# A change to a kernel

A Trainium2 kernel in raw Bass. Each change is traced through the code before it is run; then its result is given, and at the end why.

## The inputs

From the reference program:

~~~python
kernel_name = 'mk_macaron_d2_jaxref_r8_6a3c23'
~~~

The reference program's inputs, by name, type and shape:

~~~text
L0_attn_hidden_states: float32 [1, 1024, 512]
L0_attn_Wq: float32 [512, 4096]
L0_attn_bq: float32 [4096]
L0_attn_Wk: float32 [512, 4096]
L0_attn_bk: float32 [4096]
L0_attn_Wv: float32 [512, 4096]
L0_attn_bv: float32 [4096]
L0_attn_Wo: float32 [4096, 512]
L0_attn_bo: float32 [512]
L0_attn_gq: float32 [4096]
L0_attn_gk: float32 [4096]
L0_ffn_w12: float32 [1024, 512]
L0_ffn_b12: float32 [1024]
L0_ffn_w3: float32 [512, 512]
L0_ffn_b3: float32 [512]
L1_attn_Wq: float32 [4096, 512]
L1_attn_bq: float32 [4096]
L1_attn_Wk: float32 [1024, 512]
L1_attn_bk: float32 [1024]
L1_attn_Wv: float32 [1024, 512]
L1_attn_bv: float32 [1024]
L1_attn_Wo: float32 [512, 4096]
L1_attn_M: float32 [8, 128, 128]
L1_attn_z: float32 [8, 128]
L1_ffn_w_gate: float32 [1376, 512]
L1_ffn_w_up: float32 [1376, 512]
L1_ffn_w_down: float32 [512, 1376]
~~~

## The kernel

This version passes the check below. Parts that the changes do not touch are left out, as marked.

~~~python
from contextlib import ExitStack
import concourse.bass as bass
from concourse import mybir
F32 = mybir.dt.float32
F32R = mybir.dt.float32r
ALU = mybir.AluOpType
ACT = mybir.ActivationFunctionType
AX = mybir.AxisListType
P = 128
TOK = 1024
DM = 512
NT = TOK // P
KB = DM // P
HALF = 512
NH = TOK // HALF
CHUNK = 1024
LN_EPS = 1e-5
RMS_EPS = 1e-6
HEADS = 32
# ... lines 20 to 26 left out
IB = (INTER + P - 1) // P
QSCALE = 128.0
ROUND = float(2 ** 23)
KVH = 8
REP = HEADS // KVH
# ... lines 32 to 34 left out
def wait(eng, sem, value):
    if isinstance(value, int) and value <= 0:
        return
    eng.wait_ge(sem, value)
class Core:
    def __init__(self, nc, ctx):
        self.nc = nc
        self.sems = []
# ... lines 43 to 49 stand in the diff
        self.ps = [ctx.enter_context(nc.psum_tensor(f"ps{i}", [P, 2 * HALF], F32)) for i in range(4)]
    def open_attention(self, ctx):
        nc = self.nc
        self.rms = ctx.enter_context(nc.sbuf_tensor("rms", [P, TOK + NT], F32))
        self.cols = {n: ctx.enter_context(nc.sbuf_tensor(f"col_{n}", [P, HEADS], F32))
                     for n in ("bq", "bk", "bv", "gq", "gk")}
    def semaphore(self, ctx, name):
        s = ctx.enter_context(self.nc.semaphore(name))
# ... lines 58 to 72 left out
    def bank(self, b):
        return self.ps[b // 2][:, (b % 2) * HALF:(b % 2 + 1) * HALF]
class Chunk:
    def __init__(self, nc, ctx, name, n=CHUNK, raw=True):
# ... lines 77 to 82 left out
class Prefetch:
# ... lines 84 to 88 left out
    def high(self, act):
        act.wait_ge(self.s_in, 16)
        self.nc.scalar.activation(self.first.hi[:, :self.n], self.first.raw[:, :self.n], ACT.Copy)\
            .then_inc(self.s_hi, 1)
    def low(self, pool):
        pool.wait_ge(self.s_hi, 1)
        self.nc.gpsimd.tensor_tensor(self.first.lo[:, :self.n], self.first.raw[:, :self.n],
                                     self.first.hi[:, :self.n], ALU.subtract).then_inc(self.s_lo, 1)
class LayerNormBuffers:
    def __init__(self, nc, ctx):
        def sb(name, shape, dt=F32):
            return ctx.enter_context(nc.sbuf_tensor(f"ln_{name}", shape, dt))
        self.stats = sb("stats", [P, NT, 6])
        self.meanvar = sb("meanvar", [P, NT, 2])
        self.var, self.sd, self.r0, self.corr, self.rstd = (sb(n, [P, NT]) for n in ("var", "sd", "r0", "corr", "rstd"))
        self.xn = sb("xn", [P, 2, DM])
        self.hi = sb("xT_hi", [P, KB, TOK], F32R)
        self.lo = sb("xT_lo", [P, KB, TOK], F32R)
class LayerNorm:
    STEPS = NT + 3
    def __init__(self, core, ctx, tag, banks):
        self.core, self.nc, self.banks, b = core, core.nc, banks, core.ln
        self.stats, self.meanvar, self.var, self.sd, self.r0, self.corr, self.rstd, self.xn, self.hi, self.lo = (
# ... lines 112 to 155 stand in the diff
            self.nc.scalar.activation(self.sd[:, k:k + 1], self.var[:, k:k + 1], ACT.Sqrt).then_inc(self.s_sd, 1)
        t = k - 2
        if 0 <= t < NT:
            act.wait_ge(self.s_T, t + 1)
            self.nc.scalar.activation(self.hi[:, :, t * P:(t + 1) * P], self._psum(t), ACT.Copy)\
                .then_inc(self.s_hi, 1)
    def tensor(self, pe, k):
        t = k - 2
        if 0 <= t < NT:
            pe.wait_ge(self.s_xn, t + 1)
            wait(pe, self.s_lo, t - 1)
            for b in range(KB):
                last = self.nc.tensor.transpose(self._psum(t)[:, b, :], self.xn[:, t % 2, b * P:(b + 1) * P],
                                                self.core.ident[:])
            last.then_inc(self.s_T, 1)
def product(nc, out, pairs, start=True, stop=True):
    terms = []
    for (sh, sl), (mh, ml) in pairs:
        terms.append((sh, mh))
        if ml is not None:
            terms.append((sh, ml))
        if sl is not None:
# ... lines 178 to 181 left out
def setup_block(core, ins, following):
    nc = core.nc
    with ExitStack() as ctx:
        loaded = [core.semaphore(ctx, f"setup_loaded{t}") for t in range(NT)]
        made = core.semaphore(ctx, "setup_made")
        ln = LayerNorm(core, ctx, "setup", (0, 1))
        prefetch = Prefetch(core, ctx, "setup", following)
        block = core.open_block(ctx)
        @block.sync
        def _(sp):
            for t in range(NT):
                sp.dma_start(core.x[:, t, :], ins["x"][t * P:(t + 1) * P, :]).then_inc(loaded[t], 16)
                if t == 3:
                    prefetch.load(sp)
        @block.gpsimd
        def _(pool):
            nc.gpsimd.memset(core.ident[:], 0.0).then_inc(made, 1)
# ... lines 199 to 212 stand in the diff
            for k in range(ln.STEPS):
                ln.scalar(act, k)
                if k == 3:
                    prefetch.high(act)
        @block.tensor
        def _(pe):
            pe.wait_ge(made, 2)
            for k in range(ln.STEPS):
                ln.tensor(pe, k)
def ffn0_block(core, ins, tag, following):
    nc = core.nc
    x, xT = core.x, core.ln
    with ExitStack() as ctx:
        def sb(name, shape, dt=F32):
            return ctx.enter_context(nc.sbuf_tensor(f"{tag}_{name}", shape, dt))
        def sem(name):
            return core.semaphore(ctx, f"{tag}_{name}")
        ln = LayerNorm(core, ctx, tag, (6, 7))
        prefetch = Prefetch(core, ctx, tag, following)
# ... lines 232 to 236 left out
        sig = sb("sig", [P, 2, HALF])
# ... lines 238 to 246 left out
        biased, down_done, added = sem("biased"), sem("down_done"), sem("added")
# ... lines 248 to 252 left out
        def _(sp):
            sp.dma_start(w[1].raw[:], ins["w12"][1]).then_inc(w_in[1], 16)
            sp.dma_start(b12[:], ins["b12T"]).then_inc(bias_in, 16)
            sp.dma_start(b3[:], ins["b3"].partition_broadcast(P)).then_inc(b3_in, 16)
            for b in range(2, MB0):
                wait(sp, w_lo_done, b - 2)
                sp.dma_start(w[b % 2].raw[:], ins["w12"][b]).then_inc(w_in[b % 2], 16)
                if b == 2:
                    sp.dma_start(w3[:], ins["w3T"]).then_inc(w3_in, 16)
            sp.wait_ge(up_done, NH * (MB0 - 1))
            prefetch.load(sp)
        @block.gpsimd
        def _(pool):
            pool.wait_ge(b3_in, 16)
            nc.gpsimd.tensor_tensor(b3[:], b3[:], core.half[:].broadcast_to([P, DM]), ALU.mult).then_inc(biased, 1)
            pool.wait_ge(biased, 1)
            for u, (mb, th) in enumerate(units):
                nc.gpsimd.tensor_tensor(x[:, u, :], x[:, u, :], b3[:], ALU.add).then_inc(biased, 1)
                if u % NH == 0:
                    pool.wait_ge(w3_hi_done, mb + 1)
                    nc.gpsimd.tensor_tensor(w3_lo[:, mb, :], w3[:, mb, :], w3_hi[:, mb, :], ALU.subtract)\
                        .then_inc(w3_lo_done, 1)
                pool.wait_ge(h_hi_done, u + 1)
# ... lines 276 to 281 stand in the diff
            for u, (mb, th) in enumerate(units):
                x1, x2 = core.bank(2 * (u % 2)), core.bank(2 * (u % 2) + 1)
                if th == 0 and mb + 1 < MB0:
                    v.wait_ge(w_hi_done, mb + 1)
                    nxt = w[(mb + 1) % 2]
                    nc.vector.tensor_tensor(nxt.lo[:], nxt.raw[:], nxt.hi[:], ALU.subtract).then_inc(w_lo_done, 1)
                v.wait_ge(sig_done, u + 1)
                nc.vector.scalar_tensor_tensor(out=gated[:, u % 2, :], in0=x1, scalar=b12[:, mb:mb + 1],
                                               in1=sig[:, u % 2, :], op0=ALU.add, op1=ALU.mult)\
                    .then_inc(gated_done, 1)
                v.wait_ge(gated_done, u + 1)
                wait(v, h_lo_done, u - 1)
                nc.vector.scalar_tensor_tensor(out=h[:, u % 2, :], in0=x2, scalar=b12[:, MB0 + mb:MB0 + mb + 1],
# ... lines 295 to 300 stand in the diff
                    nc.vector.scalar_tensor_tensor(out=x[:, k, :], in0=core.bank(4 + k % 2), scalar=0.5,
                                                   in1=x[:, k, :], op0=ALU.mult, op1=ALU.add).then_inc(added, 1)
                    v.wait_ge(added, k + 1)
                ln.vector(v, k)
        @block.scalar
        def _(act):
            def w_split(b):
                act.wait_ge(w_in[b % 2], 16 * ((b + 1) // 2))
                wait(act, up_done, NH * (b - 1))
                nc.scalar.activation(w[b % 2].hi[:], w[b % 2].raw[:], ACT.Copy).then_inc(w_hi_done, 1)
            def split(u):
                mb, th = units[u]
                act.wait_ge(h_done, u + 1)
                nc.scalar.activation(h_hi[:, mb, tok(th)], h[:, u % 2, :], ACT.Copy).then_inc(h_hi_done, 1)
            act.wait_ge(bias_in, 16)
            for u, (mb, th) in enumerate(units):
# ... lines 317 to 322 left out
                if th == 0:
                    act.wait_ge(w3_in, 16)
                    nc.scalar.activation(w3_hi[:, mb, :], w3[:, mb, :], ACT.Copy).then_inc(w3_hi_done, 1)
# ... lines 326 to 332 left out
        def _(pe):
# ... lines 334 to 342 left out
            for k in range(ln.STEPS):
                if k < NT:
                    s = slice(k * P, (k + 1) * P)
                    down = [((h_hi[:, m, s], h_lo[:, m, s]), (w3_hi[:, m, :], w3_lo[:, m, :])) for m in range(MB0)]
                    th = k * P // HALF
                    pe.wait_ge(h_lo_done, NH * (MB0 - 2) + th + 1)
                    wait(pe, added, k - 1)
                    product(nc, core.bank(4 + k % 2), down[:-1], stop=False)
                    pe.wait_ge(h_lo_done, NH * (MB0 - 1) + th + 1)
                    product(nc, core.bank(4 + k % 2), down[-1:], start=False).then_inc(down_done, 1)
                ln.tensor(pe, k)
def qkv_block(core, ins, scratch):
    nc = core.nc
    with ExitStack() as ctx:
        def sb(name, shape, dt=F32):
            return ctx.enter_context(nc.sbuf_tensor(f"qkv_{name}", shape, dt))
        def sem(name):
            return core.semaphore(ctx, f"qkv_{name}")
        Q, K, V = range(3)
        UNITS = 8
        FIRST = CHUNK // DM
        xT = core.ln
        w = [sb(f"w{t}", [P, KB, HALF]) for t in range(3)]
        w_hi = [sb(f"w{t}_hi", [P, KB, HALF], F32R) for t in range(3)]
        w_lo = [sb(f"w{t}_lo", [P, KB, HALF], F32R) for t in range(3)]
# ... lines 368 to 373 stand in the diff
        w_in = [sem(f"w_in{t}") for t in range(3)]
        w_hi_done, w_lo_done, proj_done, res_done = (sem(n) for n in
                                                     ("w_hi_done", "w_lo_done", "proj_done", "res_done"))
# ... lines 377 to 380 left out
        weights = [ins["Wq"], ins["Wk"], ins["Wv"]]
# ... lines 382 to 390 left out
        def _(sp):
# ... lines 392 to 397 left out
            for n in core.cols:
                sp.dma_start(core.cols[n][:], ins[n]).then_inc(core.cols_in, 16)
            load(0, K)
            def body(g):
                for t in (Q, K, V):
# ... lines 403 to 406 left out
                    for u in range(UNITS):
                        sp.wait_ge(res_done, g * 24 + t * UNITS + u + 1)
# ... lines 409 to 421 left out
        def _(act):
            def split(n, t, g):
                act.wait_ge(w_in[t], (g + 1) * 16)
                wait(act, proj_done, (n - 2) * UNITS)
                nc.scalar.activation(w_hi[t][:], w[t][:], ACT.Copy).then_inc(w_hi_done, 1)
            split(0, Q, 0)
            def body(g):
                for t in (Q, K, V):
# ... lines 430 to 434 left out
                    for u in range(UNITS):
# ... lines 436 to 438 left out
                        act.wait_ge(res_done, n * UNITS + u + 1)
# ... lines 440 to 443 left out
            nc.scalar.activation(sd[:], ms[:], ACT.Sqrt).then_inc(sd_done, 1)
        @block.vector
        def _(v):
            def split(n, t):
                v.wait_ge(w_hi_done, n + 1)
                nc.vector.tensor_tensor(w_lo[t][:], w[t][:], w_hi[t][:], ALU.subtract).then_inc(w_lo_done, 1)
            split(0, Q)
            v.wait_ge(core.cols_in, 16 * len(core.cols))
            def body(g):
                for t in (Q, K, V):
# ... lines 454 to 456 left out
                    for u in range(UNITS):
                        v.wait_ge(proj_done, n * UNITS + u + 1)
                        wait(v, stored[u % 4], (g * 6 + t * 2 + u // 4) * 16)
                        wait(v, sq_done, g * 16 + max(min(t * UNITS + u - 3, 16), 0))
                        if t == V:
                            nc.vector.tensor_copy(res[u % 4][:], core.bank(u % 4)).then_inc(res_done, 1)
# ... lines 463 to 470 left out
            nc.vector.tensor_scalar(ms[:, TOK:TOK + NT], core.bank(6)[:, 0:NT], 1.0 / INNER, RMS_EPS,
                                    ALU.mult, ALU.add).then_inc(ms_done, 1)
            v.wait_ge(sd_done, 1)
            nc.vector.reciprocal(r0[:], sd[:]).then_inc(rms_done, 1)
            v.wait_ge(rms_done, 1)
            nc.vector.tensor_tensor(sd[:], ms[:], r0[:], ALU.mult).then_inc(rms_done, 1)
            v.wait_ge(rms_done, 2)
            nc.vector.tensor_tensor(sd[:], sd[:], r0[:], ALU.mult).then_inc(rms_done, 1)
            v.wait_ge(rms_done, 3)
            nc.vector.tensor_scalar(sd[:], sd[:], -0.5, 1.5, ALU.mult, ALU.add).then_inc(rms_done, 1)
            v.wait_ge(rms_done, 4)
            nc.vector.tensor_tensor(core.rms[:], r0[:], sd[:], ALU.mult).then_inc(rms_done, 1)
            v.wait_ge(rms_done, 5)
            nc.vector.tensor_scalar(core.rms[:, TOK:TOK + NT], core.rms[:, TOK:TOK + NT], float(HD) ** -0.5, None,
# ... lines 485 to 490 stand in the diff
            def body(g):
                for t in (Q, K):
                    for u in range(UNITS):
                        m = g * 16 + t * UNITS + u
                        pool.wait_ge(sq_done, m + 1)
                        pool.wait_ge(acc_done, m + 2)
                        part = acc[t][:, (u % 2) * HALF:(u % 2 + 1) * HALF]
                        nc.gpsimd.tensor_tensor(part, part, sq[:, u % 2, :], ALU.add).then_inc(acc_done, 1)
            groups(pool, body)
        @block.tensor
        def _(pe):
# ... lines 502 to 512 stand in the diff
                    n = g * 3 + t
                    start = isinstance(g, int) and g == 0 and t == Q
                    if not start:
                        pe.wait_ge(w_lo_done, n + 1)
                    for u in range(UNITS):
                        if start and u == FIRST * NH:
                            pe.wait_ge(w_lo_done, 1)
                        wait(pe, res_done, n * UNITS + u - 3)
                        if t == V:
                            s = slice(u * P, (u + 1) * P)
# ... lines 523 to 530 left out
                        product(nc, core.bank(u % 4), pairs).then_inc(proj_done, 1)
# ... lines 532 to 534 left out
def attention_block(core, ins, scratch, following):
# ... lines 536 to 539 left out
    STEPS = HEADS * NT
    with ExitStack() as ctx:
        def sb(name, shape, dt=F32):
            return ctx.enter_context(nc.sbuf_tensor(f"at_{name}", shape, dt))
        def sem(name):
            return core.semaphore(ctx, f"at_{name}")
# ... lines 546 to 566 left out
        s_wo, s_added, s_bo = sem("wo_done"), sem("added"), sem("bo_added")
        ln = LayerNorm(core, ctx, "at", (0, 1))
        prefetch = Prefetch(core, ctx, "at", following)
# ... lines 570 to 587 left out
        def final(i, l):
            k = BODY * i + l - WO_LAG - (HEADS - 1) * NT if isinstance(i, int) else -1
            return k if k >= 0 else None
# ... lines 591 to 597 left out
        def _(sp):
# ... lines 599 to 611 left out
            sp.dma_start(bo[:], ins["bo"].partition_broadcast(P)).then_inc(bo_in, 16)
# ... lines 613 to 617 left out
        def _(pool):
            def part_lo(dst, a, b, done, count, arrived):
                pool.wait_ge(arrived, count)
                nc.gpsimd.tensor_tensor(dst, a, b, ALU.subtract).then_inc(done, 1)
# ... lines 622 to 627 left out
            for t in range(NT):
                nc.gpsimd.tensor_tensor(x[:, t, :], x[:, t, :], bo[:], ALU.add).then_inc(s_bo, 1)
            def step(i, l):
                p = BODY * i + l
                if exists(i, l):
                    pool.wait_ge(s_rsum, p + 1)
                    nc.gpsimd.tensor_tensor(probs[l % 4][:], probs[l % 4][:],
                                            rsums[:, l % 4:l % 4 + 1].broadcast_to([P, TOK]), ALU.mult)\
# ... lines 636 to 643 left out
                if l % NT == 5 and exists(i, l):
                    hh, par = 2 * i + l // NT, l // NT
                    part_lo(o2[par][1][:], o_raw[:], o2[par][0][:], o_lo, hh + 1, o_hi)
# ... lines 647 to 653 stand in the diff
            nc.scalar.preload_act_table(ACT.Exp)
            def k_split(h, hp):
                act.wait_ge(kn_done, h + 1)
                wait(act, s_scores, (h - 1) * NT)
                nc.scalar.activation(k2[hp][0], kn[:], ACT.Copy).then_inc(k_hi, 1)
            def v_part(h, hp):
                act.wait_ge(v_in, (h + 1) * 16)
                wait(act, s_pv, 2 * h - 2)
                nc.scalar.activation(v2[hp][0][:], v_raw[:], ACT.Copy).then_inc(v_hi, 1)
            k_split(0, 0)
            def step(i, l):
                p = BODY * i + l
                if exists(i, l, T_LAG):
                    q = p - T_LAG
                    J, jp, _, w = lagging(i, l, T_LAG)
                    for b in range(2):
# ... lines 670 to 672 left out
                        nc.scalar.activation(
                            pT2[jp][0][:, 4 * b:4 * b + 4, w * P:(w + 1) * P],
                            T_BANKS[:, b * HALF:(b + 1) * HALF].rearrange("p (k n) -> p k n", k=4),
                            ACT.Copy).then_inc(s_pT_hi, 1)
# ... lines 677 to 682 left out
                if l % 4 == OUT_LAG % 4 and exists(i, l, OUT_LAG):
# ... lines 684 to 686 left out
                    nc.scalar.activation(y2[jp][0][:], y[:], ACT.Copy).then_inc(s_y_hi, 1)
# ... lines 688 to 694 left out
                if l % NT == 5 and exists(i, l):
# ... lines 696 to 698 left out
                    nc.scalar.activation(o2[par][0][:], o_raw[:], ACT.Copy).then_inc(o_hi, 1)
# ... lines 700 to 706 left out
        def _(v):
            def k_part(h):
                v.wait_ge(k_in, (h + 1) * 16)
                wait(v, k_lo, h)
                nc.vector.scalar_tensor_tensor(out=kn[:], in0=k_raw[:], scalar=gk[:, bass.ds(h, 1)], in1=rk,
                                               op0=ALU.mult, op1=ALU.mult).then_inc(kn_done, 1)
# ... lines 713 to 717 left out
            def q_low(h, hp):
                v.wait_ge(q_hi, h + 1)
                nc.vector.scalar_tensor_tensor(out=q2[hp][1], in0=q_raw[:], scalar=gq[:, bass.ds(h, 1)],
                                               in1=q2[hp][0], op0=ALU.mult, op1=ALU.subtract).then_inc(q_lo, 1)
# ... lines 722 to 724 left out
            def step(i, l):
                p = BODY * i + l
                if l % 4 == OUT_LAG % 4 and exists(i, l, OUT_LAG):
                    J, _, _, _ = lagging(i, l, OUT_LAG)
# ... lines 729 to 733 left out
                if exists(i, l):
# ... lines 735 to 737 left out
                    nc.vector.tensor_scalar(nbias[:, l % 4:l % 4 + 1], maxes[:, l % 4:l % 4 + 1],
                                            rq[:, l % NT:l % NT + 1], -1.0, ALU.mult, ALU.mult).then_inc(s_bias, 1)
                if exists(i, l, T_LAG):
                    q = p - T_LAG
                    _, jp, _, w = lagging(i, l, T_LAG)
                    for b in range(2):
                        v.wait_ge(s_pT_hi, 2 * q + b + 1)
                        out = (slice(None), slice(4 * b, 4 * b + 4), slice(w * P, (w + 1) * P))
                        nc.vector.tensor_tensor(
                            pT2[jp][1][out], T_BANKS[:, b * HALF:(b + 1) * HALF].rearrange("p (k n) -> p k n", k=4),
                            pT2[jp][0][out], ALU.subtract).then_inc(s_pT_lo, 1)
                if exists(i, l):
                    v.wait_ge(s_exp, p + 1)
                    nc.vector.reciprocal(rsums[:, l % 4:l % 4 + 1], sums[:, l % 4:l % 4 + 1]).then_inc(s_rsum, 1)
# ... lines 752 to 757 stand in the diff
                    wait(v, s_added, p - WO_LAG)
                    nc.vector.tensor_tensor(x[:, tile, :], core.bank(WO_BANK), x[:, tile, :], ALU.add)\
                        .then_inc(s_added, 1)
                    if final(i, l) is not None:
                        v.wait_ge(s_added, STEPS - NT + final(i, l) + 1)
                        ln.vector(v, final(i, l))
# ... lines 764 to 766 left out
                if l % NT == 3 and there:
                    q_high(h, hp)
                if l % NT == 4 and there:
# ... lines 770 to 775 stand in the diff
            def step(i, l):
                p = BODY * i + l
                if exists(i, l):
# ... lines 779 to 783 left out
                    s = slice(qt * P, (qt + 1) * P)
                    for n in range(NH):
                        m = slice(n * HALF, (n + 1) * HALF)
# ... lines 787 to 824 left out
                if final(i, l) is not None:
                    pe.wait_ge(s_exp, STEPS)
# ... lines 827 to 830 left out
class Truncation:
    def __init__(self, core, ctx, tag):
        self.nc = nc = core.nc
        def sb(name):
            return ctx.enter_context(nc.sbuf_tensor(f"{tag}_{name}", [P, 2, HALF], F32))
        def sem(name):
            return core.semaphore(ctx, f"{tag}_{name}")
        self.clipped, self.mag, self.sign, self.near, self.over = (
            sb(n) for n in ("clipped", "magnitude", "sign", "nearest", "over"))
        self.s_clip, self.s_mag, self.s_near, self.s_over, self.s_floor, self.s_out = (
# ... lines 841 to 845 left out
    def magnitude(self, act, n, scale=1.0):
        s = n % 2
        act.wait_ge(self.s_clip, n + 1)
# ... lines 849 to 855 stand in the diff
        self.nc.vector.tensor_scalar(self.near[:, s, :], self.mag[:, s, :], ROUND, ROUND, ALU.add, ALU.subtract)\
            .then_inc(self.s_near, 1)
# ... lines 858 to 868 stand in the diff
    nc = core.nc
    x, xT = core.x, core.ln
    with ExitStack() as ctx:
        def sb(name, shape, dt=F32):
            return ctx.enter_context(nc.sbuf_tensor(f"{tag}_{name}", shape, dt))
        def sem(name):
            return core.semaphore(ctx, f"{tag}_{name}")
        ln = LayerNorm(core, ctx, tag, (0, 1)) if out is None else None
        prefetch = Prefetch(core, ctx, tag, following) if out is None else None
        tr = Truncation(core, ctx, tag)
        w = [core.first, Chunk(nc, ctx, f"{tag}_w")]
        wd = [sb(f"wd{i}", [P, DM]) for i in range(2)]
        wd_hi, wd_lo = sb("wd_hi", [P, IB, DM], F32R), sb("wd_lo", [P, IB, DM], F32R)
        sig = sb("sig", [P, 2, HALF])
        silu = sb("silu", [P, 2, HALF])
        inter = sb("inter", [P, IB, TOK], F32R)
        q8 = sb("q8", [P, 2, HALF])
# ... lines 886 to 891 left out
        down_done, added, stored = sem("down_done"), sem("added"), sem("stored")
        block = core.open_block(ctx)
        UP_UNITS = IB * NH
        LN_LAG = 2
        AFTER = LN_LAG + (ln.STEPS - NT if ln else 0)
        @block.sync
        def _(sp):
            for b in range(IB):
                if b >= 1:
                    wait(sp, w_lo_done, b - 2)
                    sp.dma_start(w[b % 2].raw[:], ins["wgu"][b]).then_inc(w_in[b % 2], 16)
                wait(sp, wd_lo_done, b - 1)
                sp.dma_start(wd[b % 2][:], ins["wdT"][b]).then_inc(wd_in[b % 2], 16)
            if out is None:
                sp.wait_ge(up_done, UP_UNITS)
                prefetch.load(sp)
            else:
                for t in range(NT):
                    sp.wait_ge(added, t + 1)
# ... lines 911 to 913 left out
        def _(pool):
            for b in range(IB):
                pool.wait_ge(wd_hi_done, b + 1)
                nc.gpsimd.tensor_tensor(wd_lo[:, b, :], wd[b % 2][:], wd_hi[:, b, :], ALU.subtract)\
# ... lines 918 to 928 stand in the diff
                act.wait_ge(w_in[b % 2], 16 * ((b + 1) // 2))
                wait(act, up_done, NH * (b - 1))
                nc.scalar.activation(w[b % 2].hi[:], w[b % 2].raw[:], ACT.Copy).then_inc(w_hi_done, 1)
            for n in range(UP_UNITS + 1):
                if n < UP_UNITS:
                    b, th = n // NH, n % NH
                    if th == 0:
# ... lines 936 to 938 left out
                        nc.scalar.activation(wd_hi[:, b, :], wd[b % 2][:], ACT.Copy).then_inc(wd_hi_done, 1)
# ... lines 940 to 953 left out
        def _(v):
# ... lines 955 to 958 left out
            for n in range(UP_UNITS + 1):
                if n < UP_UNITS:
                    b, th = n // NH, n % NH
                    if th == 0 and b + 1 < IB:
                        w_split(b + 1)
                    v.wait_ge(sig_done, n + 1)
                    nc.vector.scalar_tensor_tensor(out=silu[:, n % 2, :], in0=core.bank(2 * (n % 3)),
                                                   scalar=1.0 / QSCALE, in1=sig[:, n % 2, :],
                                                   op0=ALU.mult, op1=ALU.mult).then_inc(silu_done, 1)
                    v.wait_ge(silu_done, n + 1)
                    wait(v, tr.s_mag, n - 1)
                    nc.vector.tensor_tensor(tr.clipped[:, n % 2, :], core.bank(2 * (n % 3) + 1),
                                            silu[:, n % 2, :], ALU.mult).then_inc(prod_done, 1)
# ... lines 972 to 978 stand in the diff
                                               op0=ALU.mult, op1=ALU.add).then_inc(added, 1)
            for k in range(NT + AFTER):
                if k < NT:
                    v.wait_ge(down_done, k + 1)
# ... lines 983 to 990 stand in the diff
                if ln and k >= LN_LAG:
                    ln.vector(v, k - LN_LAG)
        @block.tensor
        def _(pe):
            for n in range(UP_UNITS):
                b, th = n // NH, n % NH
                s = slice(th * HALF, (th + 1) * HALF)
                wait(pe, w_lo_done, b)
                wait(pe, prod_done, n - 2)
                for part in range(2):
                    last = product(nc, core.bank(2 * (n % 3) + part), [
# ... lines 1002 to 1005 left out
            for k in range(NT + AFTER):
                if k < NT:
                    down = [((inter[:, b, k * P:(k + 1) * P], None), (wd_hi[:, b, :], wd_lo[:, b, :]))
                            for b in range(IB)]
                    th = k * P // HALF
                    wait(pe, tr.s_clip, UP_UNITS + k - 1)
                    pe.wait_ge(tr.s_out, NH * (IB - 2) + th + 1)
                    product(nc, core.bank(6 + k % 2), down[:-1], stop=False)
                    pe.wait_ge(tr.s_out, NH * (IB - 1) + th + 1)
                    product(nc, core.bank(6 + k % 2), down[-1:], start=False).then_inc(down_done, 1)
                if ln and k >= LN_LAG:
                    ln.tensor(pe, k - LN_LAG)
def retrieval_block(core, ins, following):
    nc = core.nc
    x, xT = core.x, core.ln
    with ExitStack() as ctx:
        def sb(name, shape, dt=F32):
            return ctx.enter_context(nc.sbuf_tensor(f"rt_{name}", shape, dt))
        def sem(name):
            return core.semaphore(ctx, f"rt_{name}")
        ln = LayerNorm(core, ctx, "rt", (6, 7))
        prefetch = Prefetch(core, ctx, "rt", following)
        RING = 3
        TH = NT // NH
# ... lines 1030 to 1036 stand in the diff
        ret = sb("ret", [P, 2, TH, HD])
        den, rden = sb("den", [P, 2, TH]), sb("rden", [P, 2, TH])
# ... lines 1039 to 1045 stand in the diff
        q_done, neg_done, er_done, sig_done, sig_hi_done, sig_lo_done = (
            sem(n) for n in ("q_done", "neg_done", "er_done", "sig_done", "sig_hi_done", "sig_lo_done"))
        nd_done, den_done, rden_done, ret_done, ret_T, ret_hi_done, ret_lo_done = (
            sem(n) for n in ("nd_done", "den_done", "rden_done", "ret_done", "ret_transposed", "ret_hi_done",
                             "ret_lo_done"))
        y_done, added = sem("y_done"), sem("added")
        block = core.open_block(ctx)
        UNITS = KVH * NH
        LAG = 2
        def tok(n):
            return slice(n % NH * HALF, (n % NH + 1) * HALF)
        def nd_bank(m, pair):
            return core.bank(2 + 2 * (m % 2) + pair).rearrange("p (t n) -> p t n", t=2)
        @block.sync
        def _(sp):
# ... lines 1061 to 1068 stand in the diff
            sp.wait_ge(nd_done, NH * (KVH - 1))
            prefetch.load(sp)
        @block.gpsimd
# ... lines 1072 to 1089 stand in the diff
            for n in range(UNITS + LAG + 1):
                if n < UNITS:
                    h, th = n // NH, n % NH
                    act.wait_ge(neg_done, n + 1)
                    nc.scalar.activation(sig[:, n % 2, :], sig[:, n % 2, :], ACT.Exp)
                    wait(act, sig_done, n - 1)
                    nc.scalar.activation(r[:, n % 2, :], core.bank(n % 2), ACT.Relu, bias=bq[:, h:h + 1])\
                        .then_inc(er_done, 1)
                m = n - LAG - 1
                if m >= 0:
                    act.wait_ge(ret_T, m + 1)
                    nc.scalar.activation(ret_hi[:, m // NH, tok(m)], core.bank(6 + m % 2), ACT.Copy)\
                        .then_inc(ret_hi_done, 1)
                if n < UNITS:
                    act.wait_ge(sig_done, n + 1)
                    wait(act, nd_done, n - 1)
                    nc.scalar.activation(sig_hi[:, n % 2, :], sig[:, n % 2, :], ACT.Copy).then_inc(sig_hi_done, 1)
                if n < UNITS:
                    if th == 0 and h + 1 < KVH:
                        i = (h + 1) % RING
                        act.wait_ge(w_in[(h + 1) % 2], 16 * (h // 2 + 1))
# ... lines 1111 to 1119 stand in the diff
        @block.vector
        def _(v):
            v.wait_ge(bq_in, 16)
            for n in range(UNITS + LAG + 1):
                h, th = n // NH, n % NH
                if n < UNITS:
                    v.wait_ge(q_done, n + 1)
                    wait(v, sig_lo_done, n - 1)
                    nc.vector.tensor_scalar(sig[:, n % 2, :], core.bank(n % 2), bq[:, h:h + 1], 0.0,
                                            ALU.add, ALU.min).then_inc(neg_done, 1)
                m = n - LAG
                if 0 <= m < UNITS:
# ... lines 1132 to 1136 left out
                    nc.vector.reciprocal(rden[:, m % 2, :], den[:, m % 2, :]).then_inc(rden_done, 1)
                    v.wait_ge(rden_done, m + 1)
                    wait(v, ret_T, m - 1)
                    for pair in range(2):
                        two = slice(2 * pair, 2 * pair + 2)
                        nc.vector.tensor_tensor(ret[:, m % 2, two, :], nd_bank(m, pair)[:, :, 0:HD],
                                                rden[:, m % 2, two].unsqueeze(2).broadcast_to([P, 2, HD]), ALU.mult)\
                            .then_inc(ret_done, 1)
                if n < UNITS:
                    v.wait_ge(er_done, n + 1)
                    nc.vector.tensor_tensor(sig[:, n % 2, :], sig[:, n % 2, :], r[:, n % 2, :], ALU.add)\
                        .then_inc(sig_done, 1)
                m = n - LAG - 1
                if m >= 0:
# ... lines 1151 to 1165 stand in the diff
                        .then_inc(added, 1)
                    v.wait_ge(added, k + 1)
                ln.vector(v, k)
        @block.tensor
        def _(pe):
            def project(t, heads):
                s = slice(t * P, (t + 1) * P)
                return product(nc, core.bank(t % 2), [
                    ((ret_hi[:, h, s], ret_lo[:, h, s]), (wo_hi[:, h, :], wo_lo[:, h, :])) for h in heads],
                    start=heads[0] == 0, stop=heads[-1] == KVH - 1)
            def num_den(m):
                pe.wait_ge(sig_lo_done, m + 1)
# ... lines 1178 to 1190 left out
            for n in range(UNITS):
                wait(pe, w_lo_done, n // NH)
# ... lines 1193 to 1201 left out
            pe.wait_ge(wo_lo_done, KVH - 2)
            pe.wait_ge(ret_lo_done, NH * (KVH - 2))
            pe.wait_ge(er_done, UNITS)
# ... lines 1205 to 1210 left out
            pe.wait_ge(wo_lo_done, KVH)
            for k in range(ln.STEPS):
                if k < NT:
                    pe.wait_ge(ret_lo_done, UNITS - NH + k * P // HALF + 1)
                    wait(pe, added, k - 1)
# ... lines 1216 to 1225 left out
        core = Core(nc, ctx)
        wq_first = ins["Wq_first"].rearrange("p k n -> p (k n)")
        setup_block(core, ins, following=ins["w12"][0])
# ... lines 1229 to 1235 left out
        retrieval_block(core, ins, following=ins["wgu"][0])
        ffn1_block(core, ins, "f1b", out=out)
def kernel(**inputs):
# ... lines 1239 to 1274 left out
    ins = {n: nc.dram_tensor(f"in_{n}", v.shape, mybir.dt.from_np(v.dtype), kind="ExternalInput").ap()
# ... lines 1276 to 1280 left out
~~~

## The check

Each version is built for the chip and then run in the instruction-level simulator with its race detector on. The run must end, and the outputs must be finite and agree with the reference within bounds. A version can fail by a data race, a semaphore race, a deadlock, NaN or inf, wrong values, a read of memory that it has not written, or a refusal by the build. The simulator fills memory that was never written with NaN and refuses most reads of bytes that still belong to an earlier tile.

## Change 1, to the kernel above

~~~diff
--- before.py
+++ after.py
@@ -43,7 +43,6 @@
         self.cols_in = ctx.enter_context(nc.semaphore("cols_in"))
         self.x = ctx.enter_context(nc.sbuf_tensor("x", [P, NT, DM], F32))
         self.ident = ctx.enter_context(nc.sbuf_tensor("ident", [P, P], F32))
-        self.ones = ctx.enter_context(nc.sbuf_tensor("ones", [P, P], F32))
         self.half = ctx.enter_context(nc.sbuf_tensor("half", [P, 1], F32))
         self.ln = LayerNormBuffers(nc, ctx)
         self.first = Chunk(nc, ctx, "first")
@@ -112,44 +111,54 @@
             b.stats, b.meanvar, b.var, b.sd, b.r0, b.corr, b.rstd, b.xn, b.hi, b.lo)
         def sem(name):
             return core.semaphore(ctx, f"{tag}_ln_{name}")
-        self.s_stats, self.s_aggr, self.s_var, self.s_small = (
-            sem(n) for n in ("stats_done", "aggr_done", "var_done", "small_done"))
+        self.s_stats, self.s_aggr, self.s_var, self.s_r0, self.s_corr, self.s_rstd = (
+            sem(n) for n in ("stats_done", "aggr_done", "var_done", "r0_done", "corr_done", "rstd_done"))
         self.s_sd, self.s_xn, self.s_T = sem("sd_done"), sem("xn_done"), sem("transposed")
         self.s_hi, self.s_lo = sem("hi_done"), sem("lo_done")
     def _psum(self, t):
         return self.core.bank(self.banks[t % 2]).rearrange("p (k n) -> p k n", k=KB)
+    def invert(self, v, k):
+        t = k - 1
+        if 0 <= t < NT:
+            v.wait_ge(self.s_sd, t + 1)
+            self.nc.vector.reciprocal(self.r0[:, t:t + 1], self.sd[:, t:t + 1]).then_inc(self.s_r0, 1)
     def vector(self, v, k):
         nc = self.nc
         if k < NT:
             nc.vector.bn_stats(out=self.stats[:, k, :], in_=self.core.x[:, k, :]).then_inc(self.s_stats, 1)
             v.wait_ge(self.s_stats, k + 1)
             nc.vector.bn_aggr(out=self.meanvar[:, k, :], in_=self.stats[:, k, :]).then_inc(self.s_aggr, 1)
-            v.wait_ge(self.s_aggr, k + 1)
-            nc.vector.tensor_scalar_add(self.var[:, k:k + 1], self.meanvar[:, k, 1:2], LN_EPS)\
-                .then_inc(self.s_var, 1)
         t = k - 1
         if 0 <= t < NT:
-            c, small = slice(t, t + 1), 4 * t
-            v.wait_ge(self.s_sd, t + 1)
-            nc.vector.reciprocal(self.r0[:, c], self.sd[:, c]).then_inc(self.s_small, 1)
-            v.wait_ge(self.s_small, small + 1)
-            nc.vector.tensor_scalar(self.corr[:, c], self.var[:, c], self.r0[:, c], self.r0[:, c],
-                                    ALU.mult, ALU.mult).then_inc(self.s_small, 1)
-            v.wait_ge(self.s_small, small + 2)
-            nc.vector.tensor_scalar(self.corr[:, c], self.corr[:, c], -0.5, 1.5, ALU.mult, ALU.add)\
-                .then_inc(self.s_small, 1)
-            v.wait_ge(self.s_small, small + 3)
-            nc.vector.tensor_tensor(self.rstd[:, c], self.r0[:, c], self.corr[:, c], ALU.mult)\
-                .then_inc(self.s_small, 1)
-            v.wait_ge(self.s_small, small + 4)
+            v.wait_ge(self.s_rstd, t + 1)
             wait(v, self.s_T, t - 1)
             nc.vector.tensor_scalar(self.xn[:, t % 2, :], self.core.x[:, t, :], self.meanvar[:, t, 0:1],
-                                    self.rstd[:, c], ALU.subtract, ALU.mult).then_inc(self.s_xn, 1)
+                                    self.rstd[:, t:t + 1], ALU.subtract, ALU.mult).then_inc(self.s_xn, 1)
         t = k - 3
         if t >= 0:
             v.wait_ge(self.s_hi, t + 1)
             nc.vector.tensor_tensor(self.lo[:, :, t * P:(t + 1) * P], self._psum(t),
                                     self.hi[:, :, t * P:(t + 1) * P], ALU.subtract).then_inc(self.s_lo, 1)
+    def gpsimd(self, pool, k):
+        nc = self.nc
+        if k < NT:
+            pool.wait_ge(self.s_aggr, k + 1)
+            nc.gpsimd.tensor_scalar(self.var[:, k:k + 1], self.meanvar[:, k, 1:2], LN_EPS, None, ALU.add)\
+                .then_inc(self.s_var, 1)
+        t = k - 1
+        if 0 <= t < NT:
+            c = slice(t, t + 1)
+            pool.wait_ge(self.s_r0, t + 1)
+            nc.gpsimd.tensor_tensor(self.corr[:, c], self.var[:, c], self.r0[:, c], ALU.mult).then_inc(self.s_corr, 1)
+            pool.wait_ge(self.s_corr, 3 * t + 1)
+            nc.gpsimd.tensor_tensor(self.corr[:, c], self.corr[:, c], self.r0[:, c], ALU.mult)\
+                .then_inc(self.s_corr, 1)
+            pool.wait_ge(self.s_corr, 3 * t + 2)
+            nc.gpsimd.tensor_scalar(self.corr[:, c], self.corr[:, c], -0.5, 1.5, ALU.mult, ALU.add)\
+                .then_inc(self.s_corr, 1)
+            pool.wait_ge(self.s_corr, 3 * t + 3)
+            nc.gpsimd.tensor_tensor(self.rstd[:, c], self.r0[:, c], self.corr[:, c], ALU.mult)\
+                .then_inc(self.s_rstd, 1)
     def scalar(self, act, k):
         if k < NT:
             act.wait_ge(self.s_var, k + 1)
@@ -199,14 +208,17 @@
             pool.wait_ge(made, 1)
             nc.gpsimd.affine_select(out=core.ident[:], in_=core.ident[:], compare_op=ALU.not_equal, fill=1.0,
                                     base=0, pattern=[[-1, P]], channel_multiplier=1).then_inc(made, 1)
-            nc.gpsimd.memset(core.ones[:], 1.0)
             nc.gpsimd.memset(core.half[:], 0.5)
-            prefetch.low(pool)
+            for k in range(ln.STEPS):
+                if k == 6:
+                    prefetch.low(pool)
+                ln.gpsimd(pool, k)
         @block.vector
         def _(v):
             for k in range(ln.STEPS):
                 if k < NT:
                     v.wait_ge(loaded[k], 16)
+                ln.invert(v, k)
                 ln.vector(v, k)
         @block.scalar
         def _(act):
@@ -276,6 +288,8 @@
                 nc.gpsimd.tensor_tensor(h_lo[:, mb, tok(th)], h[:, u % 2, :], h_hi[:, mb, tok(th)], ALU.subtract)\
                     .then_inc(h_lo_done, 1)
             prefetch.low(pool)
+            for k in range(ln.STEPS):
+                ln.gpsimd(pool, k)
         @block.vector
         def _(v):
             v.wait_ge(bias_in, 16)
@@ -295,6 +309,7 @@
                                                in1=gated[:, u % 2, :], op0=ALU.add, op1=ALU.mult)\
                     .then_inc(h_done, 1)
             for k in range(ln.STEPS):
+                ln.invert(v, k)
                 if k < NT:
                     v.wait_ge(down_done, k + 1)
                     v.wait_ge(biased, k + 2)
@@ -368,6 +383,7 @@
         res = [sb(f"res{i}", [P, HALF]) for i in range(4)]
         sq = sb("sq", [P, 2, HALF])
         acc = [sb(f"acc{t}", [P, TOK]) for t in (Q, K)]
+        ones = sb("ones", [P, P])
         ms = sb("ms", [P, TOK + NT])
         sd = sb("sd", [P, TOK + NT])
         r0 = sb("r0", [P, TOK + NT])
@@ -485,6 +501,7 @@
                                     ALU.mult)
         @block.gpsimd
         def _(pool):
+            nc.gpsimd.memset(ones[:], 1.0)
             for t in (Q, K):
                 nc.gpsimd.memset(acc[t][:], 0.0).then_inc(acc_done, 1)
             pool.wait_ge(acc_done, 2)
@@ -502,11 +519,11 @@
             def sums():
                 pe.wait_ge(acc_done, 2 + NGROUPS * 16)
                 for th in range(NH):
-                    nc.tensor.matmul(core.bank(4 + th), core.ones[:], acc[K][:, th * HALF:(th + 1) * HALF],
+                    nc.tensor.matmul(core.bank(4 + th), ones[:], acc[K][:, th * HALF:(th + 1) * HALF],
                                      start=True, stop=True)
                 for t in range(NT):
                     last = nc.tensor.matmul(core.bank(6)[:, t:t + 1], acc[Q][:, t * P:(t + 1) * P],
-                                            core.ones[:, 0:1], start=True, stop=True)
+                                            ones[:, 0:1], start=True, stop=True)
                 last.then_inc(sums_done, 1)
             def body(g):
                 for t in (Q, K, V):
@@ -647,7 +664,11 @@
                 if l % 4 == OUT_LAG % 4 and exists(i, l, OUT_LAG):
                     J, jp, _, _ = lagging(i, l, OUT_LAG)
                     part_lo(y2[jp][1][:], y[:], y2[jp][0][:], s_y_lo, J + 1, s_y_hi)
+                if final(i, l) is not None:
+                    ln.gpsimd(pool, final(i, l))
             steps(pool, step)
+            for k in range(NT, ln.STEPS):
+                ln.gpsimd(pool, k)
             prefetch.low(pool)
         @block.scalar
         def _(act):
@@ -752,6 +773,8 @@
                 if exists(i, l, WO_LAG):
                     _, jp, _, w = lagging(i, l, WO_LAG)
                     tile = jp * 4 + w
+                    if final(i, l) is not None:
+                        ln.invert(v, final(i, l))
                     v.wait_ge(s_wo, p - WO_LAG + 1)
                     if isinstance(i, int) and i == 0:
                         v.wait_ge(s_bo, NT)
@@ -770,6 +793,7 @@
                     q_low(h, hp)
             steps(v, step)
             for k in range(NT, ln.STEPS):
+                ln.invert(v, k)
                 ln.vector(v, k)
         @block.tensor
         def _(pe):
@@ -849,7 +873,7 @@
         wait(act, self.s_out, n - 1)
         self.nc.scalar.activation(self.mag[:, s, :], self.clipped[:, s, :], ACT.Abs, scale=scale)
         self.nc.scalar.activation(self.sign[:, s, :], self.clipped[:, s, :], ACT.Sign).then_inc(self.s_mag, 1)
-    def floor(self, v, n):
+    def nearest(self, v, n):
         s = n % 2
         v.wait_ge(self.s_mag, n + 1)
         wait(v, self.s_out, n - 1)
@@ -858,11 +882,11 @@
         v.wait_ge(self.s_near, n + 1)
         self.nc.vector.tensor_tensor(self.over[:, s, :], self.near[:, s, :], self.mag[:, s, :], ALU.is_gt)\
             .then_inc(self.s_over, 1)
-        v.wait_ge(self.s_over, n + 1)
-        self.nc.vector.tensor_tensor(self.near[:, s, :], self.near[:, s, :], self.over[:, s, :], ALU.subtract)\
-            .then_inc(self.s_floor, 1)
     def signed(self, pool, n, out):
         s = n % 2
+        pool.wait_ge(self.s_over, n + 1)
+        self.nc.gpsimd.tensor_tensor(self.near[:, s, :], self.near[:, s, :], self.over[:, s, :], ALU.subtract)\
+            .then_inc(self.s_floor, 1)
         pool.wait_ge(self.s_floor, n + 1)
         self.nc.gpsimd.tensor_tensor(out, self.near[:, s, :], self.sign[:, s, :], ALU.mult).then_inc(self.s_out, 1)
 def ffn1_block(core, ins, tag, following=None, out=None):
@@ -918,11 +942,14 @@
                     .then_inc(wd_lo_done, 1)
                 for th in range(NH):
                     tr.signed(pool, NH * b + th, inter[:, b, th * HALF:(th + 1) * HALF])
-            for t in range(NT):
-                wait(pool, added, t - 1)
-                tr.signed(pool, UP_UNITS + t, q8[:, t % 2, :])
-                if t == 1 and out is None:
+            for k in range(NT + AFTER):
+                if k < NT:
+                    wait(pool, added, k - 1)
+                    tr.signed(pool, UP_UNITS + k, q8[:, k % 2, :])
+                if k == 1 and ln:
                     prefetch.low(pool)
+                if ln and k >= LN_LAG:
+                    ln.gpsimd(pool, k - LN_LAG)
         @block.scalar
         def _(act):
             def w_split(b):
@@ -972,7 +999,7 @@
                     v.wait_ge(prod_done, n + 1)
                     tr.clip(v, n)
                 if n >= 1:
-                    tr.floor(v, n - 1)
+                    tr.nearest(v, n - 1)
             def add(t):
                 v.wait_ge(tr.s_out, UP_UNITS + t + 1)
                 nc.vector.scalar_tensor_tensor(out=x[:, t, :], in0=q8[:, t % 2, :], scalar=0.5, in1=x[:, t, :],
@@ -983,8 +1010,10 @@
                     wait(v, tr.s_mag, UP_UNITS + k - 1)
                     nc.vector.tensor_scalar(tr.clipped[:, k % 2, :], core.bank(6 + k % 2), -1.0,
                                             (QSCALE - 1) / QSCALE, ALU.max, ALU.min).then_inc(tr.s_clip, 1)
+                if ln and k >= LN_LAG:
+                    ln.invert(v, k - LN_LAG)
                 if k - 1 in range(NT):
-                    tr.floor(v, UP_UNITS + k - 1)
+                    tr.nearest(v, UP_UNITS + k - 1)
                 if k - LN_LAG in range(NT):
                     add(k - LN_LAG)
                     v.wait_ge(added, k - LN_LAG + 1)
@@ -1030,7 +1059,8 @@
         w = [core.first] + [Chunk(nc, ctx, f"rt_w{i}", HEADW, raw=i == 1) for i in range(1, RING)]
         raws = [w[0].raw, w[1].raw]
         bq = sb("bq", [P, KVH])
-        wo = sb("wo", [P, REP, DM])
+        WO_RING = 3
+        wo = [sb(f"wo{i}", [P, 2, DM]) for i in range(WO_RING)]
         wo_sum = sb("wo_sum", [P, DM])
         wo_hi, wo_lo = sb("wo_hi", [P, KVH, DM], F32R), sb("wo_lo", [P, KVH, DM], F32R)
         sig, r = sb("sig", [P, 2, HALF]), sb("r", [P, 2, HALF])
@@ -1039,7 +1069,7 @@
         sig_hi, sig_lo = sb("sig_hi", [P, 2, HALF], F32R), sb("sig_lo", [P, 2, HALF], F32R)
         ret_hi, ret_lo = sb("ret_hi", [P, KVH, TOK], F32R), sb("ret_lo", [P, KVH, TOK], F32R)
         w_in = [sem(f"w_in{i}") for i in range(2)]
-        bq_in, wo_in = sem("bq_in"), sem("wo_in")
+        bq_in, wo_in = sem("bq_in"), [sem(f"wo_in{i}") for i in range(WO_RING)]
         w_hi_done, w_lo_done = sem("w_hi_done"), sem("w_lo_done")
         wo_pairs, wo_summed, wo_hi_done, wo_lo_done = (
             sem(n) for n in ("wo_pairs", "wo_summed", "wo_hi_done", "wo_lo_done"))
@@ -1061,8 +1091,10 @@
             sp.dma_start(w[1].raw[:], ins["heads"][1]).then_inc(w_in[1], 16)
             sp.dma_start(bq[:], ins["bq1T"]).then_inc(bq_in, 16)
             for h in range(KVH):
-                wait(sp, wo_summed, h)
-                sp.dma_start(wo[:], ins["wo1T"][h].rearrange("g e n -> e g n")).then_inc(wo_in, 16)
+                for p in (2 * h, 2 * h + 1):
+                    wait(sp, wo_summed, (p - WO_RING) // 2 + 1)
+                    sp.dma_start(wo[p % WO_RING][:], ins["wo1T"][h, p % 2 * 2:p % 2 * 2 + 2]
+                                 .rearrange("g e n -> e g n")).then_inc(wo_in[p % WO_RING], 16)
                 if h + 2 < KVH:
                     wait(sp, w_lo_done, h)
                     sp.dma_start(raws[h % 2][:, :HEADW], ins["heads"][h + 2]).then_inc(w_in[h % 2], 16)
@@ -1072,18 +1104,20 @@
         def _(pool):
             for n in range(UNITS):
                 h, th = n // NH, n % NH
-                pool.wait_ge(wo_in, 16 * (h + 1))
-                nc.gpsimd.tensor_tensor(wo[:, 2 * th, :], wo[:, 2 * th, :], wo[:, 2 * th + 1, :], ALU.add)\
-                    .then_inc(wo_pairs, 1)
+                pool.wait_ge(sig_hi_done, n + 1)
+                nc.gpsimd.tensor_tensor(sig_lo[:, n % 2, :], sig[:, n % 2, :], sig_hi[:, n % 2, :], ALU.subtract)\
+                    .then_inc(sig_lo_done, 1)
                 if th == 0 and h + 1 < KVH:
                     i, raw = (h + 1) % RING, raws[(h + 1) % 2]
                     pool.wait_ge(w_hi_done, h + 1)
                     nc.gpsimd.tensor_tensor(w[i].lo[:, :HEADW], raw[:, :HEADW], w[i].hi[:, :HEADW], ALU.subtract)\
                         .then_inc(w_lo_done, 1)
-                pool.wait_ge(sig_hi_done, n + 1)
-                nc.gpsimd.tensor_tensor(sig_lo[:, n % 2, :], sig[:, n % 2, :], sig_hi[:, n % 2, :], ALU.subtract)\
-                    .then_inc(sig_lo_done, 1)
+                two = wo[n % WO_RING]
+                pool.wait_ge(wo_in[n % WO_RING], 16 * (n // WO_RING + 1))
+                nc.gpsimd.tensor_tensor(two[:, 0, :], two[:, 0, :], two[:, 1, :], ALU.add).then_inc(wo_pairs, 1)
             prefetch.low(pool)
+            for k in range(ln.STEPS):
+                ln.gpsimd(pool, k)
         @block.scalar
         def _(act):
             act.wait_ge(bq_in, 16)
@@ -1111,9 +1145,9 @@
                         wait(act, nd_done, NH * (h + 2 - RING))
                         nc.scalar.activation(w[i].hi[:, :HEADW], raws[(h + 1) % 2][:, :HEADW], ACT.Copy)\
                             .then_inc(w_hi_done, 1)
-                    if th == 1:
-                        act.wait_ge(wo_summed, h + 1)
-                        nc.scalar.activation(wo_hi[:, h, :], wo_sum[:], ACT.Copy).then_inc(wo_hi_done, 1)
+                if n % NH == 1 and n > 1:
+                    act.wait_ge(wo_summed, n // NH)
+                    nc.scalar.activation(wo_hi[:, n // NH - 1, :], wo_sum[:], ACT.Copy).then_inc(wo_hi_done, 1)
             prefetch.high(act)
             for k in range(ln.STEPS):
                 ln.scalar(act, k)
@@ -1151,15 +1185,17 @@
                     v.wait_ge(ret_hi_done, m + 1)
                     nc.vector.tensor_tensor(ret_lo[:, m // NH, tok(m)], core.bank(6 + m % 2),
                                             ret_hi[:, m // NH, tok(m)], ALU.subtract).then_inc(ret_lo_done, 1)
-                if th == 0 and 1 <= h <= KVH:
+                if th == 1 and 1 <= h <= KVH:
                     v.wait_ge(wo_hi_done, h)
                     nc.vector.tensor_tensor(wo_lo[:, h - 1, :], wo_sum[:], wo_hi[:, h - 1, :], ALU.subtract)\
                         .then_inc(wo_lo_done, 1)
-                if n < UNITS and th == 1:
-                    v.wait_ge(wo_pairs, NH * (h + 1))
-                    wait(v, wo_lo_done, h)
-                    nc.vector.tensor_tensor(wo_sum[:], wo[:, 0, :], wo[:, 2, :], ALU.add).then_inc(wo_summed, 1)
+                if th == 0 and 1 <= h <= KVH:
+                    v.wait_ge(wo_pairs, NH * h)
+                    wait(v, wo_lo_done, h - 1)
+                    a, b = (wo[(n - NH + i) % WO_RING][:, 0, :] for i in range(2))
+                    nc.vector.tensor_tensor(wo_sum[:], a, b, ALU.add).then_inc(wo_summed, 1)
             for k in range(ln.STEPS):
+                ln.invert(v, k)
                 if k < NT:
                     v.wait_ge(y_done, k + 1)
                     nc.vector.tensor_tensor(x[:, k, :], core.bank(k % 2), x[:, k, :], ALU.add)\
~~~

### Trace

1. Hunks in order.
 - Core: `ones` leaves the core (512 bytes a partition).
 - LayerNorm: `s_small` is replaced by `s_r0`, `s_corr`, `s_rstd`; the reciprocal moves to `invert` on vector; var, corr and rstd move to `gpsimd`.
 - setup: the pool runs `ln.gpsimd` with `prefetch.low` at k == 6; vector gains `invert`.
 - ffn0: the pool runs `ln.gpsimd` after `prefetch.low`; `invert` comes before `down_done`.
 - qkv: local `ones`, its memset, and two matmul operands.
 - attention: `ln.gpsimd` at the end of the pool step and in a tail; `invert` on vector.
 - Truncation: `floor` becomes `nearest`; the subtraction of `over` moves into the pool's `signed`.
 - ffn1: the pool tail becomes a loop over `NT + AFTER`; vector gains `invert`.
 - retrieval: `wo` becomes three slots of [P, 2, DM] with three `wo_in` semaphores; the pool's order changes; the sum, hi and lo steps shift.

2. LayerNorm counts. For t=0 the pool makes `s_corr` 1, 2, 3 and waits for 1, 2, 3; for t=4 it waits for 13, 14, 15; for t=7, 22, 23, 24. `rstd` is written after the last wait. Does the pool read its own `var` safely? `s_r0` at t+1 follows `s_sd` t+1, which follows `s_var` t+1. All operands are SBUF columns, legal for the pool. The vector's `xn` waits for `s_rstd` t+1. These close.

3. Setup order. At k the vector runs `invert`, bn_aggr k, then waits for `s_rstd` k. The pool at k waits for `s_aggr` k+1, then `s_r0` k, both issued before that vector wait. `prefetch.low` at pool k=6 needs `prefetch.high`, which sits after act k=3 and depends only on pool steps up to 3. No cycle.

4. ffn0. The pool's `prefetch.low` comes before `ln.gpsimd(pool, 0)`. The place of `prefetch.high` in the scalar stream is in lines left out, so nothing is claimed there. The vector adds x tile k before bn_stats k, and `invert` needs only `s_sd` k from act step k-1.

5. qkv `ones`. The memset carries no increment, but the two `acc` memsets behind it on the pool do. The Trainium skill, in its PSUM page, states that GpSimdE's queue is strict FIFO, while its GPSIMD page warns that consecutive pool instructions are no barrier between Q7 cores; completion of a later instruction needs all eight cores, each of which serves its share in order. PE waits for `acc_done` 2 + NGROUPS*16, so `ones` is written by then. The bytes only move from the core to this block.

6. Attention. Pool step with final k waits for aggr k+1 and r0 k, both made by the vector in the same step before its `s_rstd` wait. The `s_wo` and y parts depend on earlier work in the step. Some pool and scalar lines are left out; the printed ones show no cycle.

7. Truncation memory. `nearest(n)` writes `near` and `over` after `s_out` n-1, thus after `signed(n-2)` has used the slot. `signed` waits for `s_over` n+1, which also implies `s_mag` n+1, hence `sign`. The data ordering holds.

8. ffn1 tail. Does the new mix of `signed` and `ln.gpsimd` match the vector's order? Let U = UP_UNITS, LN_LAG = 2. Vector step k: clip k, `ln.invert(v, k - 2)`, `tr.nearest(v, UP_UNITS + k - 1)`, `add(k - 2)`, `ln.vector(v, k - 2)`. Pool step k: `wait(pool, added, k - 1)`, `tr.signed(pool, UP_UNITS + k, ...)`, then `ln.gpsimd(pool, k - LN_LAG)`.
 - k=0: the vector only clips; the pool stops in `signed(U)` for `s_over` U+1.
 - k=1: vector `nearest(U)` gives U+1; the pool finishes step 0 and enters `signed(U+1)`, needing U+2.
 - k=2: vector `nearest(U+1)` gives U+2, `add(0)`, and `ln.vector(0)` makes aggr 1 with no rstd wait. The pool finishes step 1; in step 2 it passes `added` 1 and stops in `signed(U+2)` for U+3.

9. Vector k=3. Before it can go on, `ln.invert(v, 1)` waits for `s_sd` 1. `s_sd` 1 needs `s_var` 1 (`act.wait_ge(self.s_var, k + 1)`), which comes from `ln.gpsimd(pool, 0)` in pool step 2. That step is held at `signed(U+2)` on `s_over` U+3. U+3 comes from `nearest(U+2)`, which stands after `ln.invert(v, 1)` in vector step 3. The cycle is vector `invert(1)` → act sqrt 0 → pool `gpsimd(0)` → pool `signed(U+2)` → vector `nearest(U+2)`. `s_over` has no other incrementer, and each queue issues in program order.
 A second cycle would stand behind it: `ln.vector(v, 1)` waits for `s_rstd` 1, made by pool step 3 behind `signed(U+3)`, which needs `nearest(U+3)` of vector step 4.

10. Is this branch reached? `ln` exists when `out is None`. The printed call is `ffn1_block(core, ins, "f1b", out=out)`, with no LayerNorm. Other calls lie in lines 1229 to 1235, left out. The signature's `following=None, out=None`, the `out is None` branches and the tag "f1b" show that the block is written for another use with a LayerNorm, but the call itself is not printed.

11. Retrieval loads. Waits `(p - 3) // 2 + 1` for p = 0, 3, 4, 5, 15 are -1, 1, 1, 2, 7. Slot 0 for p=3 is reloaded after sum 0, which read pairs 0 and 1; p=15 reuses slot 0 of pair 12, read in sum 6, so 7 sums. `wo_in` waits for n=0, 7, 15 are 16, 48, 96, and every reload is behind the prior use.

12. Retrieval sums. At n=2 the vector waits for pairs 2 and reads slots 0 and 1; at n=16, pairs 16, slots 14%3=2 and 15%3=0. Act makes hi at n=3..17 and the vector lo at n=3..17, eight each; `wo_sum` is rewritten only behind the previous lo. Pool n=2h-1 needs sum h-1 from vector n=2h-2, which needs only pairs up to pool n=2h-3. No cycle. `wo` grows from 8192 to 12288 bytes, less 512 for `ones`; HEADW is left out, so the total cannot be formed.

13. The retrieval ring and the moved operands hold up as far as printed. The ffn1 tail with a LayerNorm holds a closed cycle on every schedule, independent of timing. The remaining doubts are the unprinted call and the retrieval space. The forecast is a hang in the first ffn1 block that carries a LayerNorm.

Verdict before the run: it deadlocks (chance of passing: 6 in 100).

### Result

The version deadlocked.

~~~text
DeadlockException: Deadlock detected!
simulate(): machine quiescent with 18 timeline(s) still parked — deadlock:
  Core 0: PL waits for DVE, DVE waits for ACT, ACT waits for PL.
  The program has branches, so an instruction said to be still to come may never run.
  Core 0: PL is stuck at I-8086 (TensorTensor, kernel.py:888): f1a_over_done (Sem113) is 24 and must b
~~~

## Trying a fix

Step 9 found it: `f1a_over_done` 24 is its U+2, with `UP_UNITS` likely 22; the target is cut off. PL must run `ln.gpsimd(pool, k - LN_LAG)` before `signed(U+k)`. Reordering there keeps the vector sequence and clears step 9's second cycle too.

~~~diff
--- before.py
+++ after.py
@@ -944,4 +944,6 @@
                     tr.signed(pool, NH * b + th, inter[:, b, th * HALF:(th + 1) * HALF])
             for k in range(NT + AFTER):
+                if ln and k >= LN_LAG:
+                    ln.gpsimd(pool, k - LN_LAG)
                 if k < NT:
                     wait(pool, added, k - 1)
@@ -949,6 +951,4 @@
                 if k == 1 and ln:
                     prefetch.low(pool)
-                if ln and k >= LN_LAG:
-                    ln.gpsimd(pool, k - LN_LAG)
         @block.scalar
         def _(act):
~~~

`gpsimd(k-2)` needs the aggregate and `r0` of vector step k; the preceding `signed(U+k-1)` needs `nearest(U+k-1)`, which that step issues earlier. So `s_var` frees the next `invert`, and `s_rstd` frees `ln.vector(v, k - 2)` before `signed(U+k)` blocks the pool. No count or buffer changes. The left-out scalar order and later blocks that the hang may have hidden remain the risk; the retrieval counts printed above close. Chance of passing: 87 in 100.

The patched version passed the check.

The pass bears out the order given: with `ln.gpsimd(pool, k - LN_LAG)` first, both of step 9's cycles are gone. It does not show the left-out `INTER`, so 22 for `UP_UNITS` stays an inference, and a chip was not run. This is a cure: the same calls run in a new order on the pool, with no wait added or dropped. The printed code shows no second place to mend.

## Why change 1 failed

Each engine's stream issues its waits in order, so a wait whose only increment stands, through other engines, behind a later call of the same stream is never met. The rule comes from the code. Before the change var, corr and rstd were made on the vector itself. `s_var` t+1 came from `ln.vector(v, t)`, right behind `add(t)`, which needs only `signed(U+t)`, so a blocked `signed(U+t+2)` could not hold it.

The Trainium skill's debugging page names unsatisfiable semaphore waits as a cause of hangs, so a chip would hang too (not run).

The trace in hindsight. The forecast was right, and by the real cause. Step 9 decided it, and the run stopped at the `signed` wait that it names. Step 10 left open whether any call carries a LayerNorm, because the calls are left out; the semaphore name `f1a_over_done` shows that a call is tagged `f1a`, and the patch, which moves only a call under `if ln`, ends its deadlock, so that call carries one. Step 9's second ring is real in the failing code as well, hidden behind the first. In the patched version `ln.gpsimd(pool, 1)` gives `s_rstd` 1 before the pool enters `signed(U+3)`. Steps 4 and 6 rested partly on left-out lines, and the pass answers them; the space doubt of steps 12 and 13 was already settled by the build, which got as far as simulation.

To carry over. When part of a software-pipelined step moves to another engine, write out each engine's calls for consecutive trips, with their lags, and check that no wait there needs an increment placed after a call that in turn needs a later call of the waiting engine.
